# A change to a kernel

A Trainium2 kernel in Tile for eight cores. Each change is traced through the code before it is run; then its result is given, and at the end why.

## The inputs

From the reference program:

~~~python
kernel_name = 'mk_vit_tower_d1_tok_img768_r4_f9647e'
~~~

The reference program's inputs, by name, type and shape, before any split over the cores:

~~~text
x: bfloat16 [16, 3, 96, 96]
L0_tok_conv_w: bfloat16 [192, 3, 16, 16]
L0_tok_conv_b: bfloat16 [192]
L0_tok_pos_table: bfloat16 [1024, 192]
L0_attn_norm1_w: bfloat16 [192]
L0_attn_in_proj_W: bfloat16 [192, 1025]
L0_attn_conv_w: bfloat16 [640, 4]
L0_attn_conv_b: bfloat16 [640]
L0_attn_dt_bias: bfloat16 [1]
L0_attn_A_log: bfloat16 [1]
L0_attn_D: bfloat16 [1]
L0_attn_ssm_norm_w: bfloat16 [384]
L0_attn_out_proj_W: bfloat16 [384, 192]
L0_attn_norm2_w: bfloat16 [192]
L0_attn_mlp_W1: bfloat16 [192, 768]
L0_attn_mlp_W2: bfloat16 [768, 192]
L0_ffn_Wg: bfloat16 [192, 8]
L0_ffn_W1: bfloat16 [8, 192, 384]
L0_ffn_b1: bfloat16 [8, 384]
L0_ffn_W2: bfloat16 [8, 384, 192]
L0_ffn_b2: bfloat16 [8, 192]
~~~

## The kernel

This version passes the check below.

~~~python
import numpy as np
import concourse.bass as bass
from concourse import mybir
BF = mybir.dt.bfloat16
F32 = mybir.dt.float32
FR = mybir.dt.float32r
AF = mybir.ActivationFunctionType
OP = mybir.AluOpType
ET = mybir.EngineType
U = 76
G1 = 40
EPS = 1e-5
def input_shard_spec():
    return {"x": (("core_a", "core_b", "hbm"), None, None, None)}
def _consts():
    repa = np.zeros((128, U), np.float32)
    repb = np.zeros((128, U), np.float32)
    eq = np.zeros((128, U), np.float32)
    for im in range(2):
        o = im * G1
        for a in range(36):
            ph, pw = a // 6, a % 6
            (repb if pw >= 3 else repa)[(36 if ph >= 3 else 0) + a, o + a] = 1.0
            repa[72, o + a] = 1.0
            eq[o + a, o + a] = 1.0
    return np.concatenate([repa, repb, eq], axis=1)
def kernel(tc, ins, outs):
    nc = tc.nc
    V, S, P, PE, Y = nc.vector, nc.scalar, nc.gpsimd, nc.tensor, nc.sync
    import ml_dtypes
    cst_d = nc.inline_tensor(_consts().astype(ml_dtypes.bfloat16), name="cst_tab")
    NC = 3 * U
    with tc.sbuf_pool(name="sb", bufs=1) as sb, tc.psum_pool(name="ps", bufs=1) as ps, \
            tc.manual_schedule(engines={ET.PE, ET.Activation, ET.SP, ET.DVE, ET.Pool}):
        def st(shape, dt=BF, name=None):
            return sb.tile(shape, dt, name=name)
        def pt(shape, tag, dt=F32):
            return ps.tile(shape, dt, name=tag, tag=tag)
        def im2(ap):
            return ap.rearrange("p ... (b l) -> p ... b l", b=2)
        S.preload_act_table_set("natural_log_exp_and_others")
        cst = st([128, NC], name="cst")
        xs = st([48, 16 * U], name="xs")
        xt = st([112, 8, U], name="xt")
        cw = st([96, 2, 768], name="cw")
        posb = st([73, 384], name="posb")
        wi = st([96, 2, 1025], name="wi")
        wd = st([96, 2], name="wd")
        cwk = st([128, 5, 4], name="cwk")
        cb = st([128, 640], name="cb")
        sc = st([U, 3], name="sc")
        n1 = st([96, 2], name="n1")
        n2 = st([96, 2], name="n2")
        nw = st([128, 3], name="nw")
        wo = st([128, 3, 192], name="wo")
        w1 = st([96, 2, 768], name="w1")
        w2 = st([128, 6, 192], name="w2")
        wg = st([96, 2, 8], name="wg")
        ew1 = st([97, 8, 2, 384], name="ew1")
        ew2 = st([128, 8, 3, 192], name="ew2")
        eb2 = st([128, 192], name="eb2")
        z0 = st([128, 512], name="z0")
        ones = st([128, 128], name="ones")
        V.memset(z0[:].bitcast(F32), 0.0)
        V.memset(ones[:], 1.0)
        V.memset(xs[:, 576:16 * G1], 0.0)
        V.memset(xt[32:64, :, :].bitcast(F32), 0.0)
        V.memset(cb[:], 0.0)
        V.memset(eb2[:], 0.0)
        x = ins["x"]
        cwd = ins["L0_tok_conv_w"][:, :, :, :].rearrange("(a p) c i j -> p a (c i j)", p=96)
        pos = ins["L0_tok_pos_table"][:, :]
        def loadx(q, c, b):
            q.dma_start(out=xs[c * 16:(c + 1) * 16, b * 16 * G1:b * 16 * G1 + 576].rearrange("p (h w) -> p h w", h=6),
                        in_=x[b, c, :, :].rearrange("(ph i) w -> i ph w", i=16))
        Y.dma_start(out=cw[:, 0, :], in_=cwd[:, 0, :])
        Y.dma_start(out=cw[:, 1, :], in_=cwd[:, 1, :])
        for c, b in ((1, 1), (2, 0), (2, 1)):
            loadx(Y, c, b)
        Y.dma_start(out=cwk[:], in_=ins["L0_attn_conv_w"][:, :].rearrange("(q p) k -> p q k", p=128))
        Y.dma_start(out=cst[0:73, 0:2 * U], in_=cst_d[0:73, 0:2 * U])
        Y.dma_start(out=wd[:], in_=ins["L0_attn_in_proj_W"][:, 1024:1025].rearrange("(p c) n -> p (c n)", c=2))
        Y.dma_start(out=n1[:], in_=ins["L0_attn_norm1_w"][:].rearrange("(p c) -> p c", c=2))
        Y.dma_start(out=wi[:], in_=ins["L0_attn_in_proj_W"][:, :].rearrange("(p c) n -> p c n", c=2))
        Y.dma_start(out=sc[:, 2:3], in_=ins["L0_attn_dt_bias"][:].unsqueeze(0).to_broadcast([U, 1]))
        Y.dma_start(out=sc[:, 0:1], in_=ins["L0_attn_A_log"][:].unsqueeze(0).to_broadcast([U, 1]))
        Y.dma_start(out=cst[0:U, 2 * U:3 * U], in_=cst_d[0:U, 2 * U:3 * U])
        Y.dma_start(out=sc[:, 1:2], in_=ins["L0_attn_D"][:].unsqueeze(0).to_broadcast([U, 1]))
        Y.dma_start(out=wo[:], in_=ins["L0_attn_out_proj_W"][:, :].rearrange("(c p) n -> p c n", c=3))
        Y.dma_start(out=nw[:], in_=ins["L0_attn_ssm_norm_w"][:].rearrange("(c p) -> p c", c=3))
        Y.dma_start(out=n2[:], in_=ins["L0_attn_norm2_w"][:].rearrange("(p c) -> p c", c=2))
        Y.dma_start(out=w1[:], in_=ins["L0_attn_mlp_W1"][:, :].rearrange("(p c) n -> p c n", c=2))
        Y.dma_start(out=w2[:], in_=ins["L0_attn_mlp_W2"][:, :].rearrange("(p c) n -> p c n", c=6))
        Y.dma_start(out=wg[:], in_=ins["L0_ffn_Wg"][:, :].rearrange("(p c) n -> p c n", c=2))
        Y.dma_start(out=eb2[0:8, :], in_=ins["L0_ffn_b2"][:, :])
        Y.dma_start(out=ew1[96:97, :, 0, :], in_=ins["L0_ffn_b1"][:, :].unsqueeze(0))
        for h in range(2):
            es = slice(4 * h, 4 * h + 4)
            Y.dma_start(out=ew1[0:96, es, :, :], in_=ins["L0_ffn_W1"][es, :, :].rearrange("e (p c) n -> p e c n", c=2))
        for h in range(2):
            es = slice(4 * h, 4 * h + 4)
            Y.dma_start(out=ew2[:, es, :, :], in_=ins["L0_ffn_W2"][es, :, :].rearrange("e (p c) n -> p e c n", c=3))
        loadx(P, 0, 0)
        loadx(P, 0, 1)
        loadx(P, 1, 0)
        ident = st([128, 128], name="ident")
        P.affine_select(ident[:], ones[:], [[-1, 128]], OP.is_equal, 0.0, base=0, channel_multiplier=1)
        idU = ident[0:U, 0:U]
        for o in range(2):
            P.dma_start(out=posb[36 * o:36 * o + 36, :],
                        in_=bass.AP(pos.tensor, o * 32 * 192, [[160 * 192, 6], [5 * 192, 6], [1, 384]]))
        P.dma_start(out=posb[72:73, 0:192], in_=ins["L0_tok_conv_b"][:].unsqueeze(0))
        P.dma_start(out=cb[0:1, :], in_=ins["L0_attn_conv_b"][:].unsqueeze(0))
        repA = cst[0:73, 0:U]
        repB = cst[0:72, U:2 * U]
        eq = cst[0:U, 2 * U:3 * U]
        wt = [pt([128, 512], "bW")]
        def warm(n, cols=128):
            for _ in range(n):
                PE.matmul(wt[0][:, 0:cols], z0[:, 0:128], z0[:, 0:cols], start=True, stop=True, skip_group_check=True)
        mh = st([U, 1], F32, name="mh")
        V.memset(mh[:], -0.5)
        ee = st([U, 1], F32, name="ee")
        V.memset(ee[:], float(np.e))
        epc = st([U, 1], F32, name="epc")
        V.memset(epc[:], EPS)
        ep2 = st([U, 1], F32, name="ep2")
        V.memset(ep2[:], EPS * EPS)
        onf = st([U, 96], F32, name="onf")
        V.memset(onf[:], 1.0)
        xr = st([128, 5, U + 3], name="xr")
        V.memset(xr[:, :, 0:3], 0.0)
        hg = st([128, 4, 3, U], name="hg")
        he = st([128, 8, 3, U], name="he")
        V.memset(he[:, :, :, 36:G1], 0.0)
        V.memset(hg[:, :, :, 36:G1], 0.0)
        xF = st([97, 2, U], name="xF")
        V.memset(xF[96:97, :, :], 1.0)
        idf = st([U, U], F32, name="idf")
        V.tensor_copy(idf[:], idU)
        idh = st([U, U], mybir.dt.float16, name="idh")
        V.tensor_copy(idh[:], idU)
        nid = st([U, U], F32, name="nid")
        V.tensor_scalar(nid[:], idU, -1.0, None, OP.mult)
        hid = st([U, U], name="hid")
        V.tensor_scalar(hid[:], idU, 0.5, None, OP.mult)
        gw = st([U, 128], name="gw")
        V.memset(gw[:], 0.0)
        eqf = st([U, U], F32, name="eqf")
        def pow_rs(a, name):
            r = st([U, 1], F32, name=name)
            P.tensor_tensor(r[:], a, mh[:], OP.pow)
            return r
        def rstd(v, name, scale=1.0, eps=None, dt=F32):
            lv = st([U, 1], F32, name=name + "l")
            S.activation(lv[:], v, AF.Ln, scale=scale, bias=(epc if eps is None else eps)[:, 0:1])
            r = st([U, 1], dt, name=name)
            S.activation(r[:], lv[:], AF.Exp, scale=-0.5)
            return r
        dg = st([128, 5, 4, 128], name="dg")
        cwf = st([128, 5, 4], F32, name="cwf")
        def mkdg(eng, q, ks=range(4)):
            for k in ks:
                if eng is S:
                    S.activation(dg[:, q, k, :], ident[:], AF.Copy, scale=cwf[:, q, k:k + 1])
                else:
                    V.tensor_scalar(dg[:, q, k, :], ident[:], cwk[:, q, k:k + 1], None, OP.mult)
        pws = [pt([128, 4, 96], f"b{h}", BF) for h in range(4)]
        for h in range(4):
            PE.matmul(pws[h][:].rearrange("p j o -> p (j o)").bitcast(F32), z0[:, 0:128], z0[:, 0:192], start=True, stop=True)
        warm(3, 512)
        warm(1)
        wT = st([112, 8, 2, 96], name="wT")
        for h in range(4):
            a, jh = h % 2, h // 2
            for j in range(4):
                for u in range(2):
                    PE.transpose(pws[h][u * 64:u * 64 + 48, j, :], cw[:, a, u * 8 + 4 * jh + j:768:16], ident[0:96, 0:96])
        warm(3)
        def evw(h, f):
            a, jh = h % 2, h // 2
            f(wT[:, 4 * jh:4 * jh + 4, :, 48 * a:48 * a + 48], pws[h][0:112, :, :].rearrange("k j (p c) -> k j c p", c=2))
        xs3 = xs[:, :].rearrange("p (t j) -> p j t", j=16)
        def xcp(f, u, j):
            f(xt[64 * u:64 * u + 48, j:j + 4, :], xs3[:, 8 * u + j:8 * u + j + 4, :])
        for h in range(4):
            evw(h, S.copy)
            xcp(V.tensor_copy, h % 2, 4 * (h // 2))
        mkdg(V, 3)
        mkdg(V, 4, range(1))
        mkdg(V, 0, range(3, 4))
        def pdg(q, k):
            P.tensor_scalar(dg[:, q, k, :], ident[:], cwf[:, q, k:k + 1], 1.0, OP.mult, OP.mult)
        scf = st([U, 3], F32, name="scf")
        wdn = st([96, 2], BF, name="wdn")
        P.tensor_copy(cwf[:], cwk[:])
        P.tensor_tensor(wdn[:], wd[:], n1[:], OP.mult)
        pdg(4, 1)
        pdg(4, 2)
        pdg(4, 3)
        pdg(1, 0)
        pdg(1, 1)
        xdt = st([U, 1], F32, name="xdt")
        aexp = st([U, 1], F32, name="aexp")
        nae = st([U, 1], F32, name="nae")
        mkdg(S, 0, range(3))
        pwB = pt([U, 2, 96], "b3")
        wB = st([U, 192], name="wB")
        H = pt([U, 192], "bH")
        for i, j in enumerate((0, 1, 2, 3, 4, 5, 6, 7)):
            PE.matmul(H[:], xt[:, j, :], wT[:, j, :, :].rearrange("k c p -> k p c"), start=(i == 0), stop=False)
        PE.matmul(H[:], repB, posb[0:72, 192:384], start=False, stop=False)
        PE.matmul(H[:], repA, posb[0:73, 0:192], start=False, stop=True)
        for c in range(2):
            PE.matmul(pwB[:, c, :], wdn[:, c:c + 1].to_broadcast([96, U]), ident[0:96, 0:96], start=True, stop=True)
        S.copy(wB[:].rearrange("t (p c) -> t c p", c=2), pwB[:])
        mkdg(S, 2, range(3, 4))
        pT = pt([96, 2, U], "b0")
        def embT(dst):
            for j in range(8):
                for c in range(2):
                    PE.matmul(dst[:, c, :], wT[:, j, c, :], xt[:, j, :], start=(j + c == 0), stop=False, skip_group_check=True)
            for c in range(2):
                PE.matmul(dst[:, c, :], posb[0:72, 192 + c:384:2], repB, start=False, stop=False, skip_group_check=True)
                PE.matmul(dst[:, c, :], posb[0:73, c:192:2], repA, start=False, stop=False, skip_group_check=True)
        embT(pT)
        st1 = st([U, 6], F32, name="st1")
        mv1 = st([U, 2], F32, name="mv1")
        V.bn_stats(st1[:], H[:])
        tch = st([1, 4], F32, name="tch")
        V.bn_aggr(mv1[:], st1[:])
        V.tensor_copy(tch[0:1, 0:1], wB[0:1, 0:1])
        r2 = rstd(mv1[:, 1:2], "r2", 1.0 + EPS, ep2)
        junk0 = st([U, 192], name="junk0")
        sdt = st([U, 1], F32, name="sdt")
        V.scalar_tensor_tensor(junk0[:], H[:], mv1[:, 0:1], wB[:], OP.subtract, OP.mult, accum_out=sdt[:])
        PE.matmul(pT[:], mv1[:, 0:1].bitcast(FR).to_broadcast([U, 96]), nid[:].bitcast(FR).unsqueeze(1).to_broadcast([U, 2, U]), start=False, stop=True, skip_group_check=True)
        pBC = pt([128, 2, U], "b4")
        for q in range(2):
            PE.matmul(pBC[:, q, :], cb[:, 384 + q * 128:512 + q * 128], ones[:, 0:U], start=(q == 0), stop=False, skip_group_check=True)
        pX0 = pt([U, 128], "b5")
        PE.matmul(pX0[:], ones[:, 0:U], cb[:, 0:128], start=True, stop=False)
        pX1 = pt([U, 128], "bW")
        PE.matmul(pX1[:], ones[:, 0:U], cb[:, 128:256], start=True, stop=False)
        pX2 = pt([U, 128], "b3")
        PE.matmul(pX2[:], ones[:, 0:U], cb[:, 256:384], start=True, stop=False)
        pR2 = pt([128, U], "b1")
        PE.matmul(pR2[:], r2[:, 0:1].bitcast(FR).to_broadcast([U, 128]), idf[:].bitcast(FR), start=True, stop=True)
        hF = st([96, 2, U], name="hF")
        xep = st([U, 1], F32, name="xep")
        S.activation(xep[:], sdt[:], AF.Exp, scale=r2[:, 0:1], bias=sc[:, 2:3])
        p1 = st([U, 1], F32, name="p1")
        V.tensor_tensor(hF[:], pT[:], n1[:].unsqueeze(2).to_broadcast([96, 2, U]), OP.mult)
        S.activation(aexp[:], sc[:, 0:1], AF.Exp)
        xln = st([U, 1], F32, name="xln")
        S.activation(xln[:], xep[:], AF.Ln, bias=onf[0:U, 0:1])
        V.scalar_tensor_tensor(xdt[:], sdt[:], r2[:, 0:1], sc[:, 2:3], OP.mult, OP.add)
        r2B = st([128, U], F32, name="r2B")
        V.tensor_copy(r2B[:], pR2[:])
        V.tensor_scalar(p1[:], xep[:], 1e38, 1.0, OP.min, OP.add)
        P.tensor_copy(eqf[:], eq)
        P.tensor_copy(scf[:, 1:2], sc[:, 1:2])
        P.tensor_scalar(nae[:], aexp[:], -1.0, 0.0, OP.mult, OP.add)
        av = st([U, 1], F32, name="av")
        P.tensor_tensor(av[:], p1[:], nae[:], OP.pow)
        dtc = st([U, 1], F32, name="dtc")
        S.preload_act_table_set("silu_and_others")
        prB = pt([128, 2, U], "b0")
        for q in range(2):
            for c in range(2):
                PE.matmul(prB[:, q, :], wi[:, c, 768 + q * 128:896 + q * 128], hF[:, c, :], start=(c == 0), stop=(c == 1))
        prX = pt([128, 3, U], "b2")
        for q in range(3):
            for c in range(2):
                PE.matmul(prX[:, q, :], wi[:, c, 384 + q * 128:512 + q * 128], hF[:, c, :], start=(c == 0), stop=(c == 1))
        pz = pt([128, 3, U], "b1")
        for c3 in range(3):
            for c in range(2):
                PE.matmul(pz[:, c3, :], wi[:, c, c3 * 128:c3 * 128 + 128], hF[:, c, :], start=(c == 0), stop=(c == 1))
        def rb(n):
            return r2B[:].unsqueeze(1).to_broadcast([128, n, U])
        V.tensor_copy(tch[0:1, 0:1], prB[0:1, 0, 0:1])
        V.tensor_tensor(xr[:, 3:5, 3:], prB[:], rb(2), OP.mult)
        V.tensor_tensor(xr[:, 0:3, 3:], prX[:], rb(3), OP.mult)
        V.scalar_tensor_tensor(dtc[:], xln[:], 88.0, xdt[:], OP.min, OP.max)
        mkdg(V, 1, range(2, 4))
        mkdg(V, 2, range(1))
        zt = st([128, 3, U], name="zt")
        V.tensor_tensor(zt[:], pz[:], rb(3), OP.mult)
        mkdg(V, 2, range(1, 2))
        ddt = st([U, U], F32, name="ddt")
        P.tensor_scalar(ddt[:], eq, dtc[:, 0:1], 1.0, OP.mult, OP.mult)
        pdg(2, 2)
        for q in range(2):
            for k in range(4):
                PE.matmul(pBC[:, q, :], dg[:, 3 + q, k, :], xr[:, 3 + q, k:k + U], start=False, stop=(q == 1 and k == 3), skip_group_check=True)
        dI = st([U, U], name="dI")
        P.tensor_scalar(dI[:], eq, scf[:, 1:2], 1.0, OP.mult, OP.mult)
        a1 = st([U, 1], F32, name="a1")
        P.tensor_scalar(a1[:], mv1[:, 1:2], 1.0, EPS, OP.mult, OP.add)
        r1 = pow_rs(a1[:], "r1")
        sB = st([128, 2, U], name="sB")
        S.activation(sB[:], pBC[:], AF.Silu)
        paB = pt([U, U], "b0")
        pG = pt([U, U], "b2")
        for k in range(4):
            PE.matmul(pX0[:], xr[:, 0, k:k + U], dg[:, 0, k, :], start=False, stop=(k == 3))
        PE.matmul(paB[:], av[:, 0:1].to_broadcast([U, U]), eqf[:], start=True, stop=True)
        for k in range(4):
            PE.matmul(pX1[:], xr[:, 1, k:k + U], dg[:, 1, k, :], start=False, stop=(k == 3))
        for k in (0, 3, 2, 1):
            PE.matmul(pX2[:], xr[:, 2, k:k + U], dg[:, 2, k, :], start=False, stop=(k == 1))
        PE.matmul(pG[:], sB[:, 0, :], sB[:, 1, :], start=True, stop=True)
        Q = st([U, U], F32, name="Q")
        V.tensor_tensor_scan(Q[:], paB[:], ddt[:], 0.0, OP.mult, OP.add)
        M = st([U, U], name="M")
        V.tensor_tensor(M[:], pG[:], Q[:], OP.mult)
        wop = st([128, 3, 192], name="wop")
        for c in range(3):
            V.tensor_scalar(wop[:, c, :], wo[:, c, :], nw[:, c:c + 1], None, OP.mult)
        py = pt([128, 3, U], "b1")
        sX = st([U, 384], name="sX")
        sZ = st([128, 3, U], name="sZ")
        S.activation(sX[:, 0:128], pX0[:], AF.Silu)
        S.activation(sZ[:], zt[:], AF.Silu)
        S.activation(sX[:, 128:256], pX1[:], AF.Silu)
        S.activation(sX[:, 256:384], pX2[:], AF.Silu)
        S.preload_act_table_set("natural_log_exp_and_others")
        wt[0] = pt([128, 512], "b5")
        warm(4)
        for c, op in ((0, dI), (1, dI), (0, M), (1, M), (2, dI), (2, M)):
            PE.matmul(py[:, c, :], sX[:, c * 128:c * 128 + 128], op[:], start=(c == 0 and op is dI), stop=(c == 2 and op is M), skip_group_check=True)
        warm(5)
        g = st([128, 3, U], name="g")
        sq = st([128, 3, U], name="sq")
        for f in (0, 1):
            o = slice(2 * f, 2 + f)
            V.tensor_tensor(g[:, o, :], py[:, o, :], sZ[:, o, :], OP.mult)
        for f in (0, 1):
            o = slice(2 * f, 2 + f)
            V.tensor_tensor(sq[:, o, :], g[:, o, :], g[:, o, :], OP.mult)
        u = st([U, 192], name="u")
        V.tensor_scalar(u[:], H[:], mv1[:, 0:1], r1[:, 0:1], OP.subtract, OP.mult)
        iot = st([U, 8], F32, name="iot")
        P.iota(iot[:], [[1, 8]], base=0, channel_multiplier=0, allow_small_or_imprecise_dtypes=True)
        pmo = pt([U, 192], "b3")
        pss = pt([U, 1], "b5")
        for c in range(3):
            if c == 2:
                for k in range(3):
                    PE.matmul(pss[:], sq[:, k, :], ones[:, 0:1], start=(k == 0), stop=(k == 2))
            PE.matmul(pmo[:], g[:, c, :], wop[:, c, :], start=(c == 0), stop=(c == 2))
        wt[0] = pt([128, 512], "bW")
        wgs = pt([96, 8], "b0")
        for c in range(2):
            PE.matmul(wgs[:], ones[0:96, 0:96], wg[:, c, :], start=(c == 0), stop=(c == 1))
        pHT = pt([96, 2, U], "b1")
        embT(pHT)
        r3 = rstd(pss[:], "r3", 1.0 / 384)
        v = st([U, 192], name="v")
        V.scalar_tensor_tensor(v[:], pmo[:], r3[:, 0:1], u[:], OP.mult, OP.add)
        junk = st([U, 192], name="junk")
        svv = st([U, 1], F32, name="svv")
        S.activation(junk[:], v[:], AF.Square, scale=float(192 ** -0.5), accum_out=svv[:])
        r4 = rstd(svv[:], "r4", dt=mybir.dt.float16)
        S.preload_act_table_set("gelu_and_others")
        pR = pt([96, 2, U], "b4")
        vv = v[:].rearrange("t (p c) -> t c p", c=2)
        for c in range(2):
            PE.matmul(pR[:, c, :], vv[:, c, :], idU, start=True, stop=True)
        warm(6)
        rF = st([96, 2, U], name="rF")
        V.tensor_tensor(rF[:], pR[:], n2[:].unsqueeze(2).to_broadcast([96, 2, U]), OP.mult)
        V.tensor_copy(tch[0:1, 2:3], iot[0:1, 0:1])
        wgc = st([96, 2, 8], F32, name="wgc")
        for c in range(2):
            V.scalar_tensor_tensor(wgc[:, c, :], wgs[:], -1.0 / 192, wg[:, c, :], OP.mult, OP.add)
        gm = st([128, 6, U], name="gm")
        pms = []
        pR4 = pt([128, U], "b2")
        for h in range(2):
            pm = pt([128, 3, U], f"b{5 - 5 * h}")
            pms.append(pm)
            for k in range(3):
                c6 = 3 * h + k
                for c in range(2):
                    PE.matmul(pm[:, k, :], w1[:, c, c6:768:6], rF[:, c, :], start=(c == 0), stop=(c == 1))
            if h == 0:
                PE.matmul(pR4[:], r4[:, 0:1].to_broadcast([U, 128]), idh[:], start=True, stop=True)
        r4B = st([128, U], F32, name="r4B")
        V.tensor_copy(r4B[:], pR4[:])
        pmr = st([128, 6, U], name="pmr")
        for h in range(2):
            V.tensor_tensor(pmr[:, 3 * h:3 * h + 3, :], pms[h][:], r4B[:].unsqueeze(1).to_broadcast([128, 3, U]), OP.mult)
            S.activation(gm[:, 3 * h:3 * h + 3, :], pmr[:, 3 * h:3 * h + 3, :], AF.Gelu)
        S.preload_act_table_set("natural_log_exp_and_others")
        warm(10)
        for c6 in range(6):
            PE.matmul(H[:], gm[:, c6, :], w2[:, c6, :], start=False, stop=(c6 == 5), skip_group_check=True)
        for c6 in range(6):
            for c in range(2):
                PE.matmul(pHT[:, c, :], w2[:, c6, c:192:2], gm[:, c6, :], start=False, stop=False, skip_group_check=True)
        st2 = st([U, 6], F32, name="st2")
        mv2 = st([U, 2], F32, name="mv2")
        V.bn_stats(st2[:], H[:])
        V.bn_aggr(mv2[:], st2[:])
        r5 = rstd(mv2[:, 1:2], "r5", dt=BF)
        S.preload_act_table_set("gelu_and_others")
        hT = st([96, 2, U], F32, name="hT")
        V.tensor_copy(hT[:], pHT[:])
        warm(3)
        pM2 = pt([96, U], "b2")
        PE.matmul(pM2[:], mv2[:, 0:1].to_broadcast([U, 96]), idf[:], start=True, stop=True)
        pg = pt([U, 8], "b3")
        for c in range(2):
            PE.matmul(pg[:], hT[:, c, :], wgc[:, c, :], start=(c == 0), stop=(c == 1))
        hcT = st([96, 2, U], F32, name="hcT")
        V.tensor_tensor(hcT[:], hT[:], pM2[:].unsqueeze(1).to_broadcast([96, 2, U]), OP.subtract)
        pR5 = pt([96, U], "b4")
        PE.matmul(pR5[:], r5[:, 0:1].to_broadcast([U, 96]), idU, start=True, stop=True)
        V.tensor_tensor(xF[0:96, :, :], hcT[:], pR5[:].unsqueeze(1).to_broadcast([96, 2, U]), OP.mult)
        warm(8)
        r5h = st([U, 1], F32, name="r5h")
        V.tensor_scalar(r5h[:], r5[:], 0.5, None, OP.mult)
        m8 = st([U, 8], F32, name="m8")
        V.max(m8[:], pg[:])
        dm = st([U, 2], F32, name="dm")
        V.tensor_tensor(dm[:], m8[:, 0:2], bass.AP(m8[:].tensor, m8[:].offset + 1, [m8[:].ap[0], [-1, 2]]), OP.subtract)
        i8 = st([U, 8], mybir.dt.uint32, name="i8")
        V.max_index(i8[:], m8[:], pg[:])
        msk = st([U, 2, 8], F32, name="msk")
        V.tensor_tensor(msk[:], iot[:].unsqueeze(1).to_broadcast([U, 2, 8]), i8[:, 0:2].unsqueeze(2).to_broadcast([U, 2, 8]), OP.is_equal)
        thg = st([U, 2], F32, name="thg")
        S.activation(thg[:], dm[:], AF.Tanh, scale=r5h[:, 0:1])
        mS = st([U, 8], F32, name="mS")
        V.tensor_tensor(mS[:], msk[:, 0, :], msk[:, 1, :], OP.add)
        mD = st([U, 8], F32, name="mD")
        V.tensor_tensor(mD[:], msk[:, 0, :], msk[:, 1, :], OP.subtract)
        V.tensor_copy(tch[0:1, 3:4], thg[0:1, 0:1])
        V.scalar_tensor_tensor(gw[:, 0:8], mD[:], thg[:, 0:1], mS[:], OP.mult, OP.add)
        g2 = st([U, 8], F32, name="g2")
        V.scalar_tensor_tensor(g2[:], mD[:], thg[:, 0:1], mS[:], OP.mult, OP.add)
        gf = st([U, 8], F32, name="gf")
        V.tensor_scalar(gf[:], g2[:], 0.5, None, OP.mult)
        gT = st([128, U], name="gT")
        def real(ap):
            return bass.AP(ap.tensor, ap.offset, [*ap.ap[:-1], [G1, 2], [1, 36]])
        def up(q):
            ph = pt([128, 2, 3, 72], ("b5", "b0", "b1", "bW")[q])
            for e2_ in range(2):
                e = 2 * q + e2_
                for c3 in range(3):
                    PE.matmul(ph[:, e2_, c3, :], ew1[0:97, e, 0, c3:384:3], real(xF[0:97, 0, :]), start=True, stop=False)
                    PE.matmul(ph[:, e2_, c3, :], ew1[0:96, e, 1, c3:384:3], real(xF[0:96, 1, :]), start=False, stop=True)
            S.activation(real(he[:, 2 * q:2 * q + 2, :, :]), ph[:].rearrange("p e c (b l) -> p e c b l", b=2), AF.Gelu)
        GE = (0, 1, 6, 7)
        up(0)
        up(1)
        up(2)
        pB = pt([128, 4, 2, 36], "b2")
        for i, e in enumerate(GE):
            PE.matmul(pB[:, i, :, :], gw[:, e:e + 1].to_broadcast([U, 128]), real(hid[:, :]), start=True, stop=True)
        up(3)
        ys = {}
        def down(e, dst, lhs, first, last):
            for c3 in range(3):
                PE.matmul(dst, lhs[:, c3, :], ew2[:, e, c3, :], start=(first and c3 == 0), stop=(last and c3 == 2), skip_group_check=True)
        for e, tag in ((2, "b3"), (3, "b4"), (4, "b5"), (5, "b0")):
            ys[e] = pt([U, 192], tag)
            down(e, ys[e][:], he[:, e, :, :], True, True)
        pgT = pt([128, U], "b1")
        PE.matmul(pgT[:], gw[:], hid[:], start=True, stop=True)
        def gated(i):
            e = GE[i]
            V.tensor_tensor(real(hg[:, i, :, :]), real(he[:, e, :, :]), pB[:, i, :, :].unsqueeze(1).to_broadcast([128, 3, 2, 36]), OP.mult)
        za = st([U, 192], F32, name="za")
        zb = st([U, 192], F32, name="zb")
        S.activation(za[:], ys[2][:], AF.Copy, scale=gf[:, 2:3])
        S.activation(zb[:], ys[3][:], AF.Copy, scale=gf[:, 3:4])
        S.copy(gT[:], pgT[:])
        gated(0)
        gated(1)
        gated(2)
        for e, z in ((4, za), (5, zb)):
            V.scalar_tensor_tensor(z[:], ys[e][:], gf[:, e:e + 1], z[:], OP.mult, OP.add)
        gated(3)
        V.tensor_tensor(zb[:], za[:], zb[:], OP.add)
        for i, e in enumerate(GE):
            if i == 3:
                PE.matmul(H[:], gT[:], eb2[:], start=False, stop=False, skip_group_check=True)
            down(e, H[:], hg[:, i, :, :], False, i == 3)
        mine = st([U, 192], name="mine")
        V.tensor_tensor(mine[:], H[:], zb[:], OP.add)
        every = st([U // 2, 8, 384], name="every")
        with tc.collective(replica_groups=[list(range(8))], shared_outs=[every[:]], sems=1) as cc:
            (recv,) = cc.sems
            cc.remote_dma_broadcast_einops(every[:], mine[:], remote_sem=recv, repeat="R (q two) f -> S q R (two f)", sizes={"two": 2})
            cc.wait_inc(recv, 16, acquire=[every[:]])
        for b, q in ((0, Y), (1, Y)):
            q.dma_start(out=outs[0][b:16:2, :, :].rearrange("r (q two) d -> q r (two d)", two=2),
                        in_=every[G1 // 2 * b:G1 // 2 * b + 18, :, :])
~~~

## The check

Each version is built for the chip and then run in the instruction-level simulator with its race detector on. The run must end, and the outputs must be finite and agree with the reference within bounds. A version can fail by a data race, a semaphore race, a deadlock, NaN or inf, wrong values, a read of memory that it has not written, or a refusal by the build. The simulator fills memory that was never written with NaN and refuses most reads of bytes that still belong to an earlier tile. Tile gives a tile its slot at its first write; tiles of one tag take their slots in the order in which the code first writes them, while other ready work may be reordered; a deadlock over slots is found when the kernel is built. The race detector takes semaphore waits and drains, with what follows from them, as order. Queue order serves between TensorE's matmuls and transposes, except in the row-tile case below; on another engine it does not order a compute instruction's write after an earlier compute instruction's read, whatever the distance. It also counts as data races, when nothing orders them, two engines on one PSUM bank and 32-partition quadrant, reads included; two matmuls from different row tiles of one tiling mode into one bank and quadrant; and two Pool instructions in which different Q7 cores both read or both write the same 16 partitions, the cores being counted from each operand's start partition. A wait on an engine's compute instruction covers its earlier compute instructions. Most reads of SBUF or PSUM bytes last written under another tensor's name are refused, padding included.

## Change 1, to the kernel above

~~~diff
--- before.py
+++ after.py
@@ -204,6 +204,7 @@
         aexp = st([U, 1], F32, name="aexp")
         nae = st([U, 1], F32, name="nae")
         mkdg(S, 0, range(3))
+        mkdg(S, 2, range(1, 2))
         pwB = pt([U, 2, 96], "b3")
         wB = st([U, 192], name="wB")
         H = pt([U, 192], "bH")
@@ -216,14 +217,20 @@
         S.copy(wB[:].rearrange("t (p c) -> t c p", c=2), pwB[:])
         mkdg(S, 2, range(3, 4))
         pT = pt([96, 2, U], "b0")
-        def embT(dst):
-            for j in range(8):
+        class embT:
+            def __init__(self, dst):
+                self.ops = []
+                for j in range(8):
+                    for c in range(2):
+                        self.ops.append((dst[:, c, :], wT[:, j, c, :], xt[:, j, :], j + c == 0))
                 for c in range(2):
-                    PE.matmul(dst[:, c, :], wT[:, j, c, :], xt[:, j, :], start=(j + c == 0), stop=False, skip_group_check=True)
-            for c in range(2):
-                PE.matmul(dst[:, c, :], posb[0:72, 192 + c:384:2], repB, start=False, stop=False, skip_group_check=True)
-                PE.matmul(dst[:, c, :], posb[0:73, c:192:2], repA, start=False, stop=False, skip_group_check=True)
-        embT(pT)
+                    self.ops.append((dst[:, c, :], posb[0:72, 192 + c:384:2], repB, False))
+                    self.ops.append((dst[:, c, :], posb[0:73, c:192:2], repA, False))
+            def take(self, n):
+                for d, l, r, first in self.ops[:n]:
+                    PE.matmul(d, l, r, start=first, stop=False, skip_group_check=True)
+                self.ops = self.ops[n:]
+        embT(pT).take(20)
         st1 = st([U, 6], F32, name="st1")
         mv1 = st([U, 2], F32, name="mv1")
         V.bn_stats(st1[:], H[:])
@@ -287,7 +294,6 @@
         mkdg(V, 2, range(1))
         zt = st([128, 3, U], name="zt")
         V.tensor_tensor(zt[:], pz[:], rb(3), OP.mult)
-        mkdg(V, 2, range(1, 2))
         ddt = st([U, U], F32, name="ddt")
         P.tensor_scalar(ddt[:], eq, dtc[:, 0:1], 1.0, OP.mult, OP.mult)
         pdg(2, 2)
@@ -316,8 +322,10 @@
         M = st([U, U], name="M")
         V.tensor_tensor(M[:], pG[:], Q[:], OP.mult)
         wop = st([128, 3, 192], name="wop")
-        for c in range(3):
+        def mkwop(c):
             V.tensor_scalar(wop[:, c, :], wo[:, c, :], nw[:, c:c + 1], None, OP.mult)
+        mkwop(0)
+        mkwop(1)
         py = pt([128, 3, U], "b1")
         sX = st([U, 384], name="sX")
         sZ = st([128, 3, U], name="sZ")
@@ -330,7 +338,9 @@
         warm(4)
         for c, op in ((0, dI), (1, dI), (0, M), (1, M), (2, dI), (2, M)):
             PE.matmul(py[:, c, :], sX[:, c * 128:c * 128 + 128], op[:], start=(c == 0 and op is dI), stop=(c == 2 and op is M), skip_group_check=True)
-        warm(5)
+        pHT = pt([96, 2, U], "b0")
+        emb = embT(pHT)
+        emb.take(10)
         g = st([128, 3, U], name="g")
         sq = st([128, 3, U], name="sq")
         for f in (0, 1):
@@ -339,23 +349,24 @@
         for f in (0, 1):
             o = slice(2 * f, 2 + f)
             V.tensor_tensor(sq[:, o, :], g[:, o, :], g[:, o, :], OP.mult)
+        mkwop(2)
         u = st([U, 192], name="u")
         V.tensor_scalar(u[:], H[:], mv1[:, 0:1], r1[:, 0:1], OP.subtract, OP.mult)
         iot = st([U, 8], F32, name="iot")
         P.iota(iot[:], [[1, 8]], base=0, channel_multiplier=0, allow_small_or_imprecise_dtypes=True)
         pmo = pt([U, 192], "b3")
         pss = pt([U, 1], "b5")
-        for c in range(3):
-            if c == 2:
-                for k in range(3):
-                    PE.matmul(pss[:], sq[:, k, :], ones[:, 0:1], start=(k == 0), stop=(k == 2))
-            PE.matmul(pmo[:], g[:, c, :], wop[:, c, :], start=(c == 0), stop=(c == 2))
+        for c in range(2):
+            PE.matmul(pmo[:], g[:, c, :], wop[:, c, :], start=(c == 0), stop=False)
+        emb.take(5)
+        for k in range(3):
+            PE.matmul(pss[:], sq[:, k, :], ones[:, 0:1], start=(k == 0), stop=(k == 2))
+        PE.matmul(pmo[:], g[:, 2, :], wop[:, 2, :], start=False, stop=True)
+        emb.take(20)
         wt[0] = pt([128, 512], "bW")
-        wgs = pt([96, 8], "b0")
+        wgs = pt([96, 8], "b1")
         for c in range(2):
             PE.matmul(wgs[:], ones[0:96, 0:96], wg[:, c, :], start=(c == 0), stop=(c == 1))
-        pHT = pt([96, 2, U], "b1")
-        embT(pHT)
         r3 = rstd(pss[:], "r3", 1.0 / 384)
         v = st([U, 192], name="v")
         V.scalar_tensor_tensor(v[:], pmo[:], r3[:, 0:1], u[:], OP.mult, OP.add)
~~~

### Trace

1. The diff, in order.
 - Hunk 1 adds `mkdg(S, 2, range(1, 2))`, so ScalarE writes `dg[:, 2, 1, :]` from `ident` and `cwf`.
 - Hunk 2 turns `embT` into a class holding a list `ops`, with `take(n)` issuing from it. `pT` (tag b0) uses `take(20)`.
 - Hunk 3 removes VectorE's `mkdg(V, 2, range(1, 2))`.
 - Hunk 4 makes the `wop` loop a function, called for columns 0 and 1.
 - Hunk 5 removes `warm(5)` (tag b5) and allocates `pHT` early with tag "b0", then `emb.take(10)`.
 - Hunk 6 calls `mkwop(2)` after the `sq` products, reorders `pmo` (b3) and `pss` (b5), adds `emb.take(5)` and `emb.take(20)`, moves `wgs` from b0 to b1, and drops the old `pHT` on b1.

2. Hunk 1 and hunk 3: is `dg[:, 2, 1, :]` written once, before its read? The four diagonals of q = 2 are now k=0 by VectorE, k=1 by ScalarE (new), k=2 by `pdg(2, 2)` on Pool, and k=3 by ScalarE. The scale is `cwf[:, q, k:k + 1]`, a [128, 1] fp32 SBUF pointer, which `P.tensor_copy(cwf[:], cwk[:])` writes above the call; `mkdg(S, 0, range(3))` already follows it. The reader is the `pX2` loop in order (0, 3, 2, 1), later in the text. VectorE's version took the bf16 `cwk`; `cwf` is its exact fp32 copy, so the product is the same. Bias is the immediate default and the operands are SBUF tiles, legal for ScalarE. One writer per slice and a tracked dependency to the matmul close it.

3. Hunk 2: does the class issue the same matmuls? The constructor makes 8 × 2 = 16 entries from (j, c), then 2 × 2 = 4 entries from `posb`, 20 in all. First entry: j=0, c=0, `first` = True, so start=True. Second: j=0, c=1, False. Middle, entry 10: j=5, c=0, False. Last: c=1 with `repA`, False. The `dst[:, c, :]` slices are built before any write, but an access pattern is no write, so no slot is taken there. For `pT`, `take(20)` empties the list at once, matching the old function. The first matmul clears the bits of the whole bank; c=1's first matmul then overwrites, as the Trainium skill's PSUM page states for clear bits.

4. Hunk 5 and 6 counts: 10 + 5 + 20 = 35 against 20 entries. The first `take(10)` issues entries 0 to 9 and leaves 10. `take(5)` issues 10 to 14 and leaves 5. `take(20)` slices a list of five and issues 15 to 19, which include the four `posb` entries. Each is issued exactly once; the sum is complete before the later `w2` matmuls add to it with start=False. Between the takes lie groups in b3 and b5, other banks, so no start flag there clears `pHT`'s bits.

5. Hunk 4 and 6, `wop`: is column 2 written before `PE.matmul(pmo[:], g[:, 2, :], wop[:, 2, :], ...)`? `mkwop(2)` stands above that matmul in the text, and columns 0 and 1 stand above theirs. `pmo` starts at c=0, and stops at the last one. `pss` lies in b5, `pmo` in b3, so the two groups stay apart. This closes.

6. Removed `warm(5)`: `wt[0]` was set to b5 and `warm(4)` still writes it first; then `pss` takes b5. The next `wt[0]` takes bW. Before it, bW held `pX1`, last read by the Silu into `sX[:, 128:256]`. No data depended on the removed warm matmuls.

7. `wgs` on b1: the earlier b1 tile is `py`, last read by the two `g` products. `wgs` first writes after them, and is read by `wgc`. The next b1 tile is the `ph` of `up(2)`, written after both. That order is open to a release each time, so b1 has no cycle.

8. `pHT` on b0: who holds b0 before? `paB`, last read by the scan into `Q`. `Q` feeds `M`, and `M` feeds the `py` matmuls, all before `emb.take(10)`. The slot is free then, and `pHT` takes it at entry 0.

9. Who wants b0 next? In the MLP loop, unaltered by the diff, `pm = pt([128, 3, U], f"b{5 - 5 * h}")` gives b5 for h=0 and b0 for h=1. The pool has `bufs=1`, so tag b0 has one slot. Can `pHT` be released before `pm` of h=1 is first written? Its later accesses are
 `PE.matmul(pHT[:, c, :], w2[:, c6, c:192:2], gm[:, c6, :], start=False, ...)`
 for c6 = 0 to 5, and then `V.tensor_copy(hT[:], pHT[:])`. The release depends on all of these.

10. What do those need? `gm[:, 3:6, :]` is written by the Gelu of h=1, from `pmr[:, 3:6, :]`, from `V.tensor_tensor(pmr[...], pms[h][:], ...)` with `pms[1]`, the b0 tile. So the chain runs: `pms[1]`'s first matmul waits for the release of `pHT`; that release waits for `hT`; `hT` waits for the `w2` matmuls; those wait for `gm[:, 3:6, :]`; that waits for `pms[1]`. The `w2` matmuls also stand behind `pms[1]`'s matmuls on TensorE under the manual schedule.

11. Did this exist before? There b0 held `wgs`, last read by `wgc`, which needs nothing of the MLP, and `pHT` sat on b1, whose next user is `up(2)`, after `hT`. The move swaps them and leaves h=1 on b0, so the cycle is new. Reordering cannot break it, since every link but the queue order is a data dependency or the single slot.

12. Weighing: the diagonals, the split list, `wop` and b1 all close. The b0 cycle is certain on every schedule and is met when slots are assigned during the build, before any value could be wrong. The forecast is a deadlock over the slot of tag b0 between `pHT` and `pms[1]`.

Verdict before the run: it deadlocks (chance of passing: 2 in 100).

### Result

The version deadlocked.

~~~text
concourse.bass_interp.DeadlockException: Deadlock detected!
Tile b0_530 (needed by I-531, InstMatmult from kernel.py::398) is waiting for a slot of tag 'b0' (without tag= or offset=, a tile's tag is its name) of pool 'ps' (bufs=1); all of that tag's slots are held by b0_447.
If the tiles on a line above must be live at the same time, raise bufs= for their tag or give some of them another tag.
Core 0, ins I-532, InstMatmult from kernel.py::398 deadlocked waiting for instruction I-531, InstMatmult from kernel.py::398 to start in instruction I-532
Core 0, ins I-533, InstMatmult from kernel.py::398 deadlocked waiting for instruction I-532, InstMatmult from kernel.py::398 to start in instruction I-533
Core 0, ins I-542, InstTensorTensor from kernel.py::405 deadlocked waiting for instruction I-532, InstMatmult from kernels/tile_
~~~

## Trying a fix

Steps 9 and 10 found it: b0_530 is `pms[1]`, waiting at I-531 (line 398), and b0_447 is the early `pHT`. The last line is cut. A repair is to give these two different tags; moving `pms[1]` to b1 keeps the early `pHT` clear of `py`.

~~~diff
--- before.py
+++ after.py
@@ -391,5 +391,5 @@
         pR4 = pt([128, U], "b2")
         for h in range(2):
-            pm = pt([128, 3, U], f"b{5 - 5 * h}")
+            pm = pt([128, 3, U], f"b{5 - 4 * h}")
             pms.append(pm)
             for k in range(3):
~~~

The h=1 tile now follows `wgs` on b1. Only `wgc` reads `wgs`, and it needs nothing of the MLP; `up(2)` takes b1 after the `pmr` product. Tag b0 passes from `pHT` to `up(1)`, after `hT`. No tag or bank is added, and each product still starts its own group. The remaining risk is a fault in the split `emb` list that the build failure hid, but its 20 entries count out. Chance of passing: 93 in 100.

The patched version was refused by the build.

~~~text
[INTERNAL_ERROR] [NCC_INLA001] Unhandled exception with message: === BIR verification failed ===
Reason: Instruction output is consumed by FP32r matmult I-327 but is not rounded to FP32r
Instruction: I-190
Opcode: TensorScalarPtr
Instruction Source: (TensorScalarPtr: I-190)Source Kernel "test_kernel:timed_kernel"File "kernel.py",line 144
~~~

### A second try, on top of the first

The first fault is gone: the slot deadlock no longer shows, and the build now stops at another refusal. Line 144 is `V.tensor_scalar(nid[:], idU, -1.0, None, OP.mult)`, which is I-190 and writes plain fp32. The only reader of `nid` is the matmul that closes `pT`, so that is I-327; it takes `nid` and `mv1` through `.bitcast(FR)`, which relabels bytes and rounds nothing. Change 1 touches neither line, and the message does not show why the earlier kernel was accepted. A repair needs rounded producers or an operand type that fits what was written. The `pR2` matmul has the same slip with `r2` and `idf`. Taking all four as F32 leaves their producers alone and needs no rounding of the mean; `pM2` already uses this form.

~~~diff
--- before.py
+++ after.py
@@ -242,5 +242,5 @@
         sdt = st([U, 1], F32, name="sdt")
         V.scalar_tensor_tensor(junk0[:], H[:], mv1[:, 0:1], wB[:], OP.subtract, OP.mult, accum_out=sdt[:])
-        PE.matmul(pT[:], mv1[:, 0:1].bitcast(FR).to_broadcast([U, 96]), nid[:].bitcast(FR).unsqueeze(1).to_broadcast([U, 2, U]), start=False, stop=True, skip_group_check=True)
+        PE.matmul(pT[:], mv1[:, 0:1].to_broadcast([U, 96]), nid[:].unsqueeze(1).to_broadcast([U, 2, U]), start=False, stop=True, skip_group_check=True)
         pBC = pt([128, 2, U], "b4")
         for q in range(2):
@@ -253,5 +253,5 @@
         PE.matmul(pX2[:], ones[:, 0:U], cb[:, 256:384], start=True, stop=False)
         pR2 = pt([128, U], "b1")
-        PE.matmul(pR2[:], r2[:, 0:1].bitcast(FR).to_broadcast([U, 128]), idf[:].bitcast(FR), start=True, stop=True)
+        PE.matmul(pR2[:], r2[:, 0:1].to_broadcast([U, 128]), idf[:], start=True, stop=True)
         hF = st([96, 2, U], name="hF")
         xep = st([U, 1], F32, name="xep")
~~~

No FP32r operand is left, so the rounding rule has nothing to refuse. Shapes, banks, flags and dependencies stay, and `paB` and `pM2` already broadcast a fp32 column in a fp32 matmul. The new point is a fp32 matmul adding into `pT` with start=False after bf16 ones; PSUM holds fp32 either way. The values can only be closer to the reference. A further refusal that this one hid remains possible, and outweighs any slot risk. Chance of passing: 86 in 100.

The patched version passed the check.

The pass shows the deadlock and the refusal both gone; the patched version was not run on a chip. The patch cures the fault and keeps the early `pHT`; it gives up FP32r in two matmuls that change 1 never touched. The `pR2` edit was tested only with the `pT` one, so its need is not proven. "The values can only be closer to the reference" is unsupported: the run shows agreement within bounds.

## Why change 1 failed

The deciding rule, from the message, is that a tag with one slot, as b0 here in a pool with `bufs=1`, gives a new tile its slot only when the holder is released, so a holder whose last use needs that new tile never lets go. Before the change `wgs` held b0 at this point and needed nothing of the MLP, while `pHT` sat on b1 until `up(2)`.

The second rule comes from the refusal: an instruction like this TensorScalarPtr, which computes an operand of an FP32r matmul, must round its output to FP32r, and a bitcast where it is read rounds nothing. The kernel before the change has the same `nid` and `pT` lines and passed, so what brought the refusal out after the first try is not shown. With both operands read as F32 the rule no longer applies.

On a chip. The build stops while the instructions are being ordered, so no program exists and nothing reaches a chip.

The trace in hindsight. The forecast was right about change 1. Steps 9 and 10 decided it: they put h=1 on b0 and followed the release of `pHT` back to `pms[1]`. The message shows two links of that cycle, a matmul waiting for the one slot of b0 and a TensorTensor waiting behind it; the code gives the rest.

Recounted: 16 + 4 = 20 entries, taken as 10, 5 and 5. Step 11's comparison also holds. The run of change 1 tests none of the other steps, since the build stopped. The patched version keeps `wgs` on b1 and the split list, and it passed, which fits steps 2 to 8 but tests no hunk alone. The FP32r refusal lay outside the trace, on lines that the diff does not touch.

To carry over. When a tile is moved to another tag with one slot, list the later tiles of that tag, computed names such as `f"b{5 - 5 * h}"` included, and check that none must be written before the moved tile's last reader can run.
